# A change to a kernel

A Trainium2 kernel in raw Bass. Each change is traced through the code before it is run; then its result is given, and at the end why.

## The inputs

From the reference program:

~~~python
kernel_name = 'mk_xattn_ffn_d4_seqx_r8_e6ba6d'
~~~

The reference program's inputs, by name, type and shape:

~~~text
x: float32 [4, 256, 128]
ctx_1024: float32 [4, 512, 128]
mask_BxS2_bk0: bool [4, 512]
mask_1x1xSxS2_bk0: bool [1, 1, 256, 512]
mask_BxS2_bf1: bool [4, 512]
L0_xattn_g1: float32 [128]
L0_xattn_b1: float32 [128]
L0_xattn_g2: float32 [128]
L0_xattn_b2: float32 [128]
L0_xattn_Wq: float32 [128, 1024]
L0_xattn_Wkv: float32 [128, 2048]
L0_xattn_Wout: float32 [1024, 128]
L0_ffn_Wg: float32 [128, 8]
L0_ffn_Ws1: float32 [128, 256]
L0_ffn_Ws3: float32 [128, 256]
L0_ffn_Ws2: float32 [256, 128]
L0_ffn_We1: float32 [8, 128, 256]
L0_ffn_We3: float32 [8, 128, 256]
L0_ffn_We2: float32 [8, 256, 128]
L1_xattn_Wq: float32 [128, 128]
L1_xattn_Wk: float32 [128, 128]
L1_xattn_Wv: float32 [128, 128]
L1_xattn_Wo: float32 [128, 128]
L1_xattn_bo: float32 [128]
L1_ffn_routing_W: float32 [8, 128]
L1_ffn_expert_bias: float32 [8]
L1_ffn_sW1: float32 [128, 64]
L1_ffn_sb1: float32 [64]
L1_ffn_sW2: float32 [64, 128]
L1_ffn_sb2: float32 [128]
L1_ffn_rW1: float32 [8, 128, 64]
L1_ffn_rb1: float32 [8, 64]
L1_ffn_rW2: float32 [8, 64, 128]
L1_ffn_rb2: float32 [8, 128]
L2_xattn_Wq: float32 [128, 128]
L2_ffn_W1: float32 [8, 128, 512]
L2_ffn_b1: float32 [8, 512]
L2_ffn_W2: float32 [8, 512, 128]
L2_ffn_b2: float32 [8, 128]
L2_ffn_gate_W: float32 [128, 8]
L2_ffn_shared_W: float32 [128, 128]
L2_ffn_shared_b: float32 [128]
L2_ffn_gamma: float32 [128]
L2_ffn_beta: float32 [128]
L3_xattn_Wq: float32 [128, 128]
L3_xattn_bq: float32 [128]
L3_xattn_Wk: float32 [128, 128]
L3_xattn_bk: float32 [128]
L3_xattn_Wv: float32 [128, 128]
L3_xattn_bv: float32 [128]
L3_xattn_Wo: float32 [128, 128]
L3_xattn_bo: float32 [128]
L3_ffn_gate_w: float32 [128, 4]
L3_ffn_gate_b: float32 [4]
L3_ffn_sw1: float32 [2, 128, 512]
L3_ffn_sb1: float32 [2, 512]
L3_ffn_sw2: float32 [2, 512, 128]
L3_ffn_sb2: float32 [2, 128]
L3_ffn_rw1: float32 [4, 128, 512]
L3_ffn_rb1: float32 [4, 512]
L3_ffn_rw2: float32 [4, 512, 128]
L3_ffn_rb2: float32 [4, 128]
~~~

## The kernel

This version passes the check below. Parts that the changes do not touch are left out, as marked.

~~~python
import math
from contextlib import ExitStack
import concourse.bass as bass
from concourse import mybir
ALU = mybir.AluOpType
ACT = mybir.ActivationFunctionType
F32 = mybir.dt.float32
F32R = mybir.dt.float32r
U8 = mybir.dt.uint8
AX_X = mybir.AxisListType.X
AX_XY = mybir.AxisListType.XY
P = 128
D = 128
EPS = 1e-5
FAR = 1e30
NEVER = 3.0e38
HEADS = 16
MOE = {
# ... lines 19 to 25 left out
def build(nc, a, out):
    B, S, _ = a["x"].shape
    S2 = a["ctx_1024"].shape[1]
    NT, CT = S // P, S2 // P
    KV0 = S2 + S
    HALF = HEADS // 2
    ATT = {
# ... lines 33 to 36 left out
    with ExitStack() as ctx:
        def sb(name, shape, dt=F32):
            return ctx.enter_context(nc.sbuf_tensor(name, shape, dt))
        wq0 = sb("wq0", [P, 1024])
# ... lines 41 to 66 left out
        ident = sb("ident", [P, P])
        rowmask = sb("rowmask", [P, 2 + HEADS])
# ... lines 69 to 71 left out
        bias1 = sb("bias1", [P, NT, S2])
        bias2 = sb("bias2", [P, NT, S])
        mask1_u8 = sb("mask1_u8", [P, NT, S2], U8)
        tok = sb("tok", [P, 2, CT + NT, D])
        X = tok[:, :, CT:CT + NT, :]
        xin = sb("xin", [P, 2, NT, D])
        nrm = sb("nrm", [P, CT + NT, D])
        stats = sb("stats", [P, CT + NT, 6])
        mv = sb("mv", [P, CT + NT, 2])
        var_eps = sb("var_eps", [P, CT + NT])
        rstd = sb("rstd", [P, CT + NT])
        ctxT = sb("ctxT", [P, 2, S2])
        kvT = sb("kvT", [P, KV0])
        xnT = sb("xnT", [P, 2, S])
        mask_u8 = sb("mask_u8", [P, 2, 2, S2], U8)
        bias0 = sb("bias0", [P, KV0])
        bias3 = bias0[:, 0:S2]
        with nc.sbuf_tensor("keysT", [P, HALF, KV0], F32) as keysT, \
                nc.sbuf_tensor("qm", [P, HEADS, S], F32) as qm:
            pass
# ... lines 92 to 102 stand in the diff
        linv_wide = sb("linv_wide", [P, 2, NT, P])
        o_raw = sb("o_raw", [P, 2, S])
        oT = sb("oT", [P, HALF, S])
        hT = keysT[:, 0:4, 0:512].rearrange("p a (b c) -> p a b c", b=2)
        act_tmp = prob[:, :, 0:S]
        logit = sb("logit", [P, NT, 8])
        top8 = sb("top8", [P, NT, 8])
        cut = sb("cut", [P, NT, 8])
# ... lines 111 to 114 left out
        combT = sb("combT", [16, S])
# ... lines 116 to 121 left out
        ps = ctx.enter_context(nc.psum_tensor("ps", [P, 8, 512], F32))
# ... lines 123 to 130 left out
        names = ["bv_wide", "bv_out", "bo3", "stats", "rstd", "normed", "xT", "xnT", "x_done", "vals_zeroed", "big0_loaded", "big2_loaded", "big3_loaded", "dve_step", "pool_step", "stored", "ended"]
        for t in PHASES:
            if t[0] == "a":
                names += [t + "_" + n for n in ("proj", "ev_dve", "ev_act", "qproj", "qm", "scores", "biased", "exped",
                                                "turned", "pt_dve", "y")]
                if t != "a2":
                    names += [t + "_" + n for n in ("pt_act", "av", "o_raw", "linv", "r", "oT",
                                                    "qm_act")]
            else:
                names += [t + "_" + n for n in ("logits", "logit", "r_act", "comb", "up", "act", "down", "y_used")]
                names += ["f0_h"] if t == "f0" else [t + "_" + n for n in ("combT", "combT_sb", "b2", "r_mid")]
        names += ["f1_r_pool", "f2_sh", "f2_gl", "f2_e_stats", "f2_e_rstd"]
        s = {n: sem(n) for n in names}
        nums = sorted(x.num for x in s.values())
        assert nums == list(range(nums[0], nums[0] + len(nums)))
# ... lines 146 to 158 stand in the diff
        def before(t, r, name):
            once = {"stats": NT, "rstd": 1, "normed": NT, "xT": NT, "xnT": 1, "x_done": NT}[name]
            more = {"stats": CT + NT, "rstd": 1, "normed": CT + NT, "xT": CT, "xnT": 1}.get(name, 0)
            return once * nth(t, r) + more * min(nth(t, r), 2)
        def since(t, r, name):
            if r == 0:
                return 0
            if t == "a2":
                return {"proj": 1 + NT, "scores": NT, "biased": NT, "exped": NT, "turned": NT, "pt_dve": NT,
                        "y": NT}.get(name, 1)
            if t[0] == "a":
                nj, nch, units = len(proj_jobs(t)), HEADS // ATT[t]["hpc"], HEADS * NT
                if t != "a0" and name in ("proj", "ev_act", "ev_dve"):
                    return 8 if name == "ev_dve" else 9
# ... lines 173 to 179 stand in the diff
                    "r_act": 3 if t == "f1" else 1}.get(name, 1)
        def proj_jobs(t, r=0):
            if t == "a0":
                keys = [(hi - lo, wkv0[:, P * c:P * c + P], kvT[:, lo:hi])
                        for c in range(HALF) for lo, hi in ((0, S2), (S2, KV0))]
                return keys + [(512, kvT[:, P * k:P * k + P], wkv0[:, 1024 + 512 * j:1536 + 512 * j])
                               for k in range(KV0 // P) for j in range(2)]
            return []
        def proj_out(t, j):
            if t == "a0":
                if j < 2 * HALF:
                    lo, hi = ((0, S2), (S2, KV0))[j % 2]
# ... lines 192 to 197 stand in the diff
            return 4 + half if t == "a0" or u % 2 == 0 else 1 + 2 * half
        def expert_groups(t):
            e, n = MOE[t]["routed"], MOE[t]["shared"]
            if t == "f1":
                return [[8]] + [[i, i + 1] for i in range(0, e, 2)]
# ... lines 203 to 215 left out
        def _(sp):
            issued = {"early": 0, "rest": 0}
            def early(dst, src):
                sp.dma_start(dst, src).then_inc(w_early, 16)
                issued["early"] += 1
            def rest(dst, src):
                sp.dma_start(dst, src).then_inc(w_rest, 16)
                issued["rest"] += 1
            def col(name):
                return a[name].rearrange("(p o) -> p o", o=1)
            def load_pair(pair):
                for r in range(2):
                    one = bass.ds(2 * pair + r, 1)
                    for dst, src in (
# ... lines 230 to 234 left out
                        sp.dma_start(dst, src).then_inc(loaded, 16)
# ... lines 236 to 288 left out
            with sp.Fori(0, B // 2) as i:
                def load_big(which, dst, src):
                    sp.dma_start(dst, src).then_inc(s[which], 16)
# ... lines 292 to 298 left out
                sp.wait_ge(s["x_done"], before("f0", 1, "x_done") + NT)
# ... lines 300 to 302 left out
                sp.wait_ge(s["x_done"], before("f2", 1, "x_done") + NT)
# ... lines 304 to 307 left out
                sp.wait_ge(s["x_done"], before("a3", 1, "x_done") + NT)
                load_pair((i + 1) % (B // 2))
                for r in range(2):
                    sp.wait_ge(s["x_done"], before("f3", r, "x_done") + NT)
# ... lines 312 to 320 left out
        def _(pool):
# ... lines 322 to 332 left out
            for t in range(NT):
                nc.gpsimd.affine_select(out=bias2[:, t, :], in_=bias2[:, t, :], compare_op=ALU.is_ge, fill=-FAR,
                                        base=P * t, pattern=[[-1, S]], channel_multiplier=1).then_inc(consts_ready, 1)
# ... lines 336 to 344 left out
            with pool.Fori(0, B // 2):
                def root(mean_var, tmp, dst, signal):
# ... lines 347 to 349 left out
                    nc.gpsimd.tensor_tensor(dst, tmp, neg_half[:, 0:tmp.shape[1]], ALU.pow).then_inc(signal, 1)
                n_pool = [0]
                def ready_next(t, r):
                    n = before(t, r, "stats")
                    if t == "a0":
                        pool.wait_ge(s["stats"], n + CT + NT)
# ... lines 356 to 366 left out
                for n, (t, r) in enumerate(RUNS):
                    if (t, r) == ("f0", 0):
                        pool.wait_ge(s["x_done"], before(t, r, "x_done"))
                        nc.gpsimd.memset(vals_pad, 0.0).then_inc(s["vals_zeroed"], 1)
# ... lines 371 to 377 left out
        def _(pe):
            mm, tr = nc.tensor.matmul, nc.tensor.transpose
            pe.wait_ge(consts_ready, N_CONSTS)
            def constant_out():
                pe.wait_ge(s["bv_wide"], 1)
                pe.wait_ge(s["x_done"], before("f0", 0, "x_done"))
                for c in range(4):
                    m = mm(ps[:, 6, 0:D], vals[:, 2 + c, 0:P], wo_pad["a3"][:, c, :], start=(c == 0), stop=(c == 3))
                m.then_inc(s["bv_out"], 1)
            def turn_x(t, r):
                ready, seen = before(t, r, "normed"), before(t, r, "xnT")
                if t == "a0":
                    for k in range(CT):
                        pe.wait_ge(s["normed"], ready + k + 1)
                        tr(ps[:, 7, P * k:P * k + P], nrm[:, k, :], ident[:]).then_inc(s["xT"], 1)
                    ready += CT + NT
                    pe.wait_ge(s["xnT"], seen + 1)
                for k in range(NT):
                    pe.wait_ge(s["normed"], ready + k + 1)
                    tr(ps[:, 7, P * k:P * k + P], nrm[:, CT + k, :], ident[:]).then_inc(s["xT"], 1)
            def route(t, r):
                if t[0] == "a":
                    return
                pe.wait_ge(s["xnT"], before(t, r, "xnT") + 1)
                if t == "f0":
                    pe.wait_ge(w_rest, N_REST)
                for k in range(NT):
                    m = mm(ps[:, 7, 8 * k:8 * k + MOE[t]["routed"]], xnT[:, r, P * k:P * k + P], w_gate[t][:],
                           start=True, stop=True)
                if t == "f2":
                    for k in range(NT):
                        m = mm(ps[:, 7, S + P * k:S + P * k + P], xnT[:, r, P * k:P * k + P], w_shared2[:],
# ... lines 410 to 416 stand in the diff
                                   since(t, r, "ev_act" if k % 2 else "ev_dve") + k // 2 + 1)
                    mm(ps[:, j % 6, 0:n], lhsT, rhs, start=True, stop=True).then_inc(s[t + "_proj"], 1)
            def stacked_projections(t, r):
                for g in range(4):
                    if g == 2:
                        pe.wait_ge(s["x_done"], before(t, r, "x_done"))
                    for w, rhs in ((1, ctxT[:, r, :]), (0, xnT[:, r, :])):
                        for k in range(4):
                            m = mm(stack_out(g, w == 1)[32 * k:32 * k + 32, :], wqkv[t][:, w, 32 * g:32 * g + 32], rhs,
                                   start=True, stop=True)
                        m.then_inc(s[t + "_proj"], 1)
                pe.wait_ge(s[t + "_ev_dve"], since(t, r, "ev_dve") + 2)
# ... lines 429 to 442 stand in the diff
                if t == "a0":
                    nj = len(proj_jobs(t))
                    pe.wait_ge(s[t + "_ev_dve"], since(t, r, "ev_dve") + (nj + 1) // 2)
                    pe.wait_ge(s[t + "_ev_act"], since(t, r, "ev_act") + nj // 2)
                U = HEADS * NT
                def scores(u):
                    h, qt = unit(t, u)
                    if t == "a0":
                        pe.wait_ge(s[t + ("_qm_act" if h // 2 % 2 else "_qm")],
                                   since(t, r, "qm") + 2 * (h // 4) + h % 2 + 1)
                    else:
                        pe.wait_ge(s[t + "_ev_dve"], since(t, r, "ev_dve") + (4 if u == 1 else 2 * (h // 4) + 2))
                        pe.wait_ge(s[t + ("_qm_act" if h % 4 >= 2 else "_qm")],
                                   since(t, r, "qm") + 2 * (h // 4) + h % 2 + 1)
                    if u >= 2:
                        pe.wait_ge(s[t + "_biased"], since(t, r, "biased") + u - 1)
                    if t == "a0":
                        lhsT, kt = qm[:, h, P * qt:P * qt + P], keysT[:, h // 2, :]
                        mm(ps[:, 2 * (u % 2), 0:512], lhsT, kt[:, 0:512], start=True, stop=True)
                        m = mm(ps[:, 2 * (u % 2) + 1, 0:nk - 512], lhsT, kt[:, 512:nk], start=True, stop=True)
                    else:
                        m = mm(ps[:, 2 * (u % 2), :], qst_m[:, h, P * qt:P * qt + P], kst[:, h // 4, :],
                               start=True, stop=True)
                    m.then_inc(s[t + "_scores"], 1)
                def turn(u):
                    pe.wait_ge(s[t + "_exped"], since(t, r, "exped") + u + 1)
                    if t != "a0" and u == 0:
                        pe.wait_ge(s[t + "_ev_dve"], since(t, r, "ev_dve") + 8)
                        pe.wait_ge(s[t + "_ev_act"], since(t, r, "ev_act") + 9)
                    ago = 1 if t == "a0" else 2
                    for g in range(2):
                        if u >= ago:
                            pe.wait_ge(s[t + ("_pt_act" if g else "_pt_dve")], since(t, r, "pt_dve") + u - ago + 1)
                        for k in range(half):
                            kk = g * half + k
# ... lines 478 to 512 stand in the diff
                        route(*after)
                nch = HEADS // hpc
                wo = wo0 if t == "a0" else wo_pad[t]
                pe.wait_ge(s[t + "_oT"], since(t, r, "oT") + nch)
                for qt in range(NT):
                    for c in range(nch):
                        m = mm(ps[:, 6, P * qt:P * qt + P], oT[:, c, P * qt:P * qt + P], wo[:, c, :],
                               start=(c == 0), stop=(c == nch - 1))
                    m.then_inc(s[t + "_y"], 1)
            def attention2(r, after):
                t = "a2"
                pe.wait_ge(s["x_done"], before(t, r, "x_done"))
                mm(ps[:, 0, 0:S], wq2[:], ctxT[:, r, 0:S], start=True, stop=True).then_inc(s[t + "_proj"], 1)
                for k in range(NT):
                    mm(ps[:, 1, P * k:P * k + P], ctxT[:, r, P * k:P * k + P], wq2[:], start=True, stop=True) \
                        .then_inc(s[t + "_proj"], 1)
                mm(ps[:, 6, 0:S], wq2[:], xnT[:, r, :], start=True, stop=True).then_inc(s[t + "_qproj"], 1)
                pe.wait_ge(s[t + "_qm"], since(t, r, "qm") + 1)
                pe.wait_ge(s[t + "_ev_dve"], since(t, r, "ev_dve") + 1)
                pe.wait_ge(s[t + "_ev_act"], since(t, r, "ev_act") + 1)
                for qt in range(NT):
                    mm(ps[:, 2 + qt, 0:S], qm[:, 0, P * qt:P * qt + P], keysT[:, 0, 0:S], start=True, stop=True) \
                        .then_inc(s[t + "_scores"], 1)
                turn_x(*after)
                for qt in range(NT):
                    pe.wait_ge(s[t + "_exped"], since(t, r, "exped") + qt + 1)
                    for k in range(qt + 1):
                        m = tr(ps[:, 4 + qt, P * k:P * k + P], prob[:, qt, P * k:P * k + P], ident[:])
                    m.then_inc(s[t + "_turned"], 1)
                route(*after)
                for qt in range(NT):
                    pe.wait_ge(s[t + "_pt_dve"], since(t, r, "pt_dve") + qt + 1)
# ... lines 545 to 548 left out
            def mixture(t, r, after):
                cfg = MOE[t]
                ne, nch = cfg["routed"] + cfg["shared"], cfg["chunks"]
# ... lines 552 to 556 left out
                units = [(g, c) for g in range(len(groups)) for c in range(nch)]
# ... lines 558 to 572 left out
                def down(g):
                    pe.wait_ge(s[t + ("_h" if t == "f0" else "_act")], since(t, r, "up") + nch * (g + 1))
                    for i, e in enumerate(groups[g]):
# ... lines 576 to 578 left out
                        elif r == 1 and t == "f0":
                            pe.wait_ge(s["x_done"], before(t, r, "x_done"))
# ... lines 581 to 589 left out
                def turn_weights():
                    pe.wait_ge(s["x_done"], before(t, r, "x_done"))
# ... lines 592 to 616 left out
            with pe.Fori(0, B // 2):
                turn_x(*RUNS[0])
                for n, (t, r) in enumerate(RUNS):
                    after = RUNS[n + 1] if n + 1 < len(RUNS) else None
                    if n and RUNS[n - 1][0][0] == "f" and t[0] == "a":
                        pe.wait_ge(s["x_done"], before(t, r, "x_done"))
# ... lines 623 to 625 left out
                    if t[0] == "f":
                        mixture(t, r, after)
                        continue
                    pe.wait_ge(s["xnT"], before(t, r, "xnT") + (2 if t == "a0" else 1))
                    if t == "a2":
                        attention2(r, after)
                        continue
# ... lines 633 to 639 stand in the diff
                iteration_end(pe, "pe")
        @block.scalar
        def _(act):
            f = nc.scalar.activation
            def attention(t, r, after):
                nk, hpc = ATT[t]["nk"], ATT[t]["hpc"]
                half = nk // P // 2
                U = HEADS * NT
                def exps(u):
                    act.wait_ge(s[t + "_biased"], since(t, r, "biased") + u + 1)
                    p = prob[:, u % 4, 0:nk]
                    h, qt = unit(t, u)
# ... lines 652 to 662 stand in the diff
                    act.wait_ge(s[t + "_r"], since(t, r, "r") + c + 1)
# ... lines 664 to 674 stand in the diff
                        exps(i)
                    if after and i == 18:
                        ready_tokens(*after)
                    if after and i == (U + 4 if after[0] == "f1" else 27):
                        ready_router(*after)
            def stacked(t, g, keys):
                j = 1 if keys else 0
                dst, src = (kst if keys else qst)[:, g, :], stack_out(g, keys)
                if t == "a3":
                    ins = f(dst, src, ACT.Identity, bias=bqk3_split[:, j, g:g + 1], scale=split[:, j:j + 1])
                else:
                    ins = f(dst, src, ACT.Copy, scale=split[:, j:j + 1])
                ins.then_inc(s[t + "_ev_act"], 1)
            def stacked_queries(t, r, h):
                act.wait_ge(s[t + "_ev_dve"], since(t, r, "ev_dve") + 2 * (h // 4) + 2)
                f(qst_m[:, h, :], qst[:, h // 4, :], ACT.Copy, scale=lane8[:, h % 4:h % 4 + 1]) \
                    .then_inc(s[t + "_qm_act"], 1)
            def ready_tokens(t, r):
                n = before(t, r, "xT")
                if t == "a0":
                    act.wait_ge(w_early, N_EARLY)
                    act.wait_ge(s["xT"], n + CT + NT)
                    if r == 1:
                        act.wait_ge(s["a0_qproj"], HALF)
                    f(kvT[:, S2:KV0], ps[:, 7, 0:S], ACT.Identity, bias=gb0[:, 3:4], scale=gb0[:, 2:3]) \
# ... lines 700 to 702 left out
                nc.scalar.copy(xnT[:, r, :], ps[:, 7, 0:S]).then_inc(s["xnT"], 1)
            def ready_router(t, r):
                if t == "f0":
                    act.wait_ge(s[t + "_logit"], since(t, r, "logit") + 1)
                    f(rt[1][:], logit[:], ACT.Exp, scale=-1.0).then_inc(s[t + "_r_act"], 1)
                elif t == "f1":
# ... lines 709 to 711 left out
                    f(rt[1][:], rt[1][:], ACT.Exp, scale=-1.0).then_inc(s[t + "_r_act"], 1)
# ... lines 713 to 720 left out
            def mixture(t, r, after):
                groups, nch = expert_groups(t), MOE[t]["chunks"]
                for u in range(len(groups) * nch):
                    if after and u == 3 * nch:
                        ready_tokens(*after)
                    if after and t != "f1" and u == (5 * nch if t == "f0" else 4 * nch + nch // 2):
                        ready_router(*after)
                    e, c = groups[u // nch][0], u % nch
                    act.wait_ge(s[t + "_up"], since(t, r, "up") + u + 1)
                    h = hT[:, u % 8 // 2, u % 2, :]
                    if t == "f0":
                        if u >= 4:
                            act.wait_ge(s[t + "_h"], since(t, r, "h") + u - 3)
                        f(act_tmp[:, u % 4, :], ps[:, u % 4, 0:S], ACT.Silu).then_inc(s[t + "_act"], 1)
                        continue
                    if u >= 8:
                        act.wait_ge(s[t + "_down"], since(t, r, "down") + down_before(t, u))
                    col = e // 2 if t == "f1" else e * nch + c
                    f(h, ps[:, u % 4, 0:S], {"f1": ACT.Silu, "f2": ACT.Gelu, "f3": ACT.Relu}[t],
# ... lines 740 to 742 left out
            with act.Fori(0, B // 2):
                ready_tokens(*RUNS[0])
                for n, (t, r) in enumerate(RUNS):
                    after = RUNS[n + 1] if n + 1 < len(RUNS) else None
                    if t[0] == "f":
                        mixture(t, r, after)
                        continue
# ... lines 750 to 769 stand in the diff
                            f(p, p, ACT.Exp, bias=negmax[:, qt:qt + 1], scale=-1.0, accum_out=lsum[:, 0, qt:qt + 1]) \
                                .then_inc(s[t + "_exped"], 1)
# ... lines 772 to 777 stand in the diff
                            stacked(t, j // 2, j % 2 == 0)
                        for h in (2, 3):
                            stacked_queries(t, r, h)
                        if t == "a1":
                            act.wait_ge(s["vals_zeroed"], 1)
                        act.wait_ge(s[t + "_proj"], since(t, r, "proj") + 9)
                        nc.scalar.copy(vals_pad[:, :, :, 0:8], ps[:, 4, :].rearrange("p (k h i) -> p k h i", k=CT, i=8)) \
                            .then_inc(s[t + "_ev_act"], 1)
                        attention(t, r, after)
                iteration_end(act, "act")
        @block.vector
        def _(dve):
# ... lines 790 to 795 left out
            def spread(src, lo, hi):
                for k in range(lo, hi):
                    ins = v.bn_stats(stats[:, k, :], src[:, k, :])
# ... lines 799 to 801 left out
            def normed(src, lo, hi, n_rstd):
                dve.wait_ge(s["rstd"], n_rstd)
                for k in range(lo, hi):
                    v.tensor_scalar(nrm[:, k, :], src[:, k, :], mv[:, k, 0:1], rstd[:, k:k + 1], ALU.subtract, ALU.mult) \
                        .then_inc(s["normed"], 1)
            def ready_spread(t, r):
                if nth(t, r) >= 2:
                    dve.wait_ge(s["x_done"], NT * (nth(t, r) - 1))
                dve.wait_ge(s["xT"], before(t, r, "xT"))
# ... lines 811 to 814 left out
            def ready_normed(t, r):
# ... lines 816 to 819 left out
                normed(tok[:, r], 0, CT + NT, n + 1)
                dve.wait_ge(s["normed"], m + CT + NT)
                spread(nrm, CT, CT + NT)
            def ready_normed_twice(t, r):
                if t == "a0":
                    normed(nrm, CT, CT + NT, before(t, r, "rstd") + 2)
            def ready_context(t, r):
                if t != "a0":
                    return
                dve.wait_ge(w_early, N_EARLY)
                dve.wait_ge(s["xT"], before(t, r, "xT") + CT)
                if r == 1:
                    dve.wait_ge(s["a0_qproj"], HALF)
                v.tensor_scalar(kvT[:, 0:S2], ps[:, 7, 0:S2], gb0[:, 0:1], gb0[:, 1:2], ALU.mult, ALU.add) \
                    .then_inc(s["xnT"], 1)
            def attention(t, r, after):
                nk, hpc, rows, scale = (ATT[t][x] for x in ("nk", "hpc", "rows", "scale"))
                half = nk // P // 2
                U = HEADS * NT
                def add_bias(u):
                    dve.wait_ge(s[t + "_scores"], since(t, r, "scores") + u + 1)
                    if u >= 4:
                        dve.wait_ge(s[t + "_turned"], since(t, r, "turned") + 2 * (u - 3))
                    b = 2 * (u % 2)
                    sc = ps[:, b:b + 2, :].rearrange("p b n -> p (b n)")[:, 0:nk]
                    bias = {"a0": bias0[:], "a1": bias1[:, unit(t, u)[1], :], "a3": bias3[:]}[t]
                    v.tensor_tensor_reduce(out=prob[:, u % 4, 0:nk], in0=sc, in1=bias, scale=-scale, scalar=NEVER,
# ... lines 847 to 857 stand in the diff
                    dve.wait_ge(s[t + "_exped"], since(t, r, "exped") + NT * hpc * (c + 1))
                    hs = slice(hpc * c, hpc * c + hpc)
                    link(v.reciprocal(linv[:, hs, :], lsum[:, hs, :]))
                    if c >= 2:
                        dve.wait_ge(s[t + "_r"], since(t, r, "r") + c - 1)
                    for qt in range(NT):
                        ins = v.tensor_copy(linv_wide[:, c % 2, qt, :].rearrange("p (h r) -> p h r", h=hpc),
                                            linv[:, hs, qt:qt + 1].broadcast_to([P, hpc, rows]))
                    ins.then_inc(s[t + "_linv"], 1)
                def scale_out(c):
                    dve.wait_ge(s[t + "_r"], since(t, r, "r") + c + 1)
# ... lines 869 to 879 stand in the diff
                        stacked_queries(t, r, 4 * (i // 8 + 1) + i % 8 // 2)
                    if after and i == 8:
                        ready_spread(*after)
                    if after and i == 11:
                        ready_normed(*after)
# ... lines 885 to 892 left out
                    if 3 <= i < U + 3:
                        copy_turned(i - 3)
                if t != "a0":
# ... lines 896 to 898 left out
                for k in range(NT):
                    v.tensor_tensor(X[:, r, k, :], X[:, r, k, :], ps[:, 6, P * k:P * k + P], ALU.add) \
                        .then_inc(s["x_done"], 1)
                if after and after[0] == "f1":
                    ready_weights(*after)
            def stacked(t, r, g, keys):
                j = 1 if keys else 0
                dst, src = (kst if keys else qst)[:, g, :], stack_out(g, keys)
                dve.wait_ge(s[t + "_ev_act"], since(t, r, "ev_act") + 2 * g + 2 - j)
# ... lines 908 to 912 left out
                ins.then_inc(s[t + "_ev_dve"], 1)
            def stacked_queries(t, r, h):
                dve.wait_ge(s[t + "_ev_dve"], since(t, r, "ev_dve") + 2 * (h // 4) + 2)
                v.tensor_scalar(qst_m[:, h, :], qst[:, h // 4, :], lane8[:, h % 4:h % 4 + 1], None, ALU.mult) \
                    .then_inc(s[t + "_qm"], 1)
            def attention2(r, after):
                t = "a2"
                ready_spread(*after)
                dve.wait_ge(s[t + "_proj"], since(t, r, "proj") + 1)
                v.tensor_copy(keysT[:, 0, 0:S], ps[:, 0, 0:S]).then_inc(s[t + "_ev_dve"], 1)
                dve.wait_ge(s[t + "_qproj"], since(t, r, "qproj") + 1)
                v.tensor_copy(qm[:, 0, :], ps[:, 6, 0:S]).then_inc(s[t + "_qm"], 1)
                ready_normed(*after)
                for qt in range(NT):
                    dve.wait_ge(s[t + "_scores"], since(t, r, "scores") + qt + 1)
                    v.tensor_tensor_reduce(out=prob[:, qt, 0:S], in0=ps[:, 2 + qt, 0:S], in1=bias2[:, qt, :],
                                           scale=-float(D ** -0.5), scalar=NEVER, op0=ALU.add, op1=ALU.min,
                                           accum_out=negmax[:, qt:qt + 1]).then_inc(s[t + "_biased"], 1)
                for qt in range(NT):
                    dve.wait_ge(s[t + "_turned"], since(t, r, "turned") + qt + 1)
                    n = P * (qt + 1)
                    v.tensor_copy(probT[:, NT * qt:NT * qt + qt + 1, :], ps[:, 4 + qt, 0:n].rearrange("p (k q) -> p k q", q=P)) \
                        .then_inc(s[t + "_pt_dve"], 1)
# ... lines 936 to 938 left out
                for qt in range(NT):
                    dve.wait_ge(s[t + "_y"], since(t, r, "y") + NT)
                    v.scalar_tensor_tensor(out=X[:, r, qt, :], in0=ps[:, 6, P * qt:P * qt + P], scalar=linv[:, 0, qt:qt + 1],
                                           in1=X[:, r, qt, :], op0=ALU.mult, op1=ALU.add).then_inc(s["x_done"], 1)
# ... lines 943 to 976 left out
            def ready_weights(t, r):
# ... lines 978 to 991 left out
                if t == "f1":
                    v.tensor_tensor(comb[:, r, :, 0:E], rt[3][:, :, 0:E], rt[0][:, :, 0:E], ALU.mult).then_inc(s[t + "_comb"], 1)
# ... lines 994 to 1016 left out
            def mixture(t, r, after):
                groups, nch = expert_groups(t), MOE[t]["chunks"]
# ... lines 1019 to 1029 left out
                def add_expert(n, e):
                    dve.wait_ge(s[t + "_down"], since(t, r, "down") + n + 1)
                    for k in range(NT):
# ... lines 1033 to 1035 left out
                        v.scalar_tensor_tensor(out=total[:, k, :], in0=ps[:, 4 + n % 2, P * k:P * k + P],
                                               scalar=comb[:, r, k, e:e + 1], in1=total[:, k, :], op0=ALU.mult,
                                               op1=ALU.add).then_inc(s["x_done" if last else t + "_y_used"], 1)
                def turned_weights():
                    dve.wait_ge(s[t + "_combT"], since(t, r, "combT") + 1)
                    v.tensor_copy(combT[0:ne, :], ps[0:ne, 6, 0:S]).then_inc(s[t + "_combT_sb"], 1)
# ... lines 1042 to 1068 left out
                for k in range(NT):
# ... lines 1070 to 1072 left out
                    else:
                        ins.then_inc(s["x_done"], 1)
                if t == "f2":
# ... lines 1076 to 1081 left out
                    for k in range(NT):
                        ins = v.tensor_scalar(acc[:, k, :], acc[:, k, :], end_mv[:, k, 0:1], end_rstd[:, k:k + 1],
                                              ALU.subtract, ALU.mult)
                    for j, op in ((1, ALU.mult), (2, ALU.add)):
# ... lines 1086 to 1089 left out
                    for k in range(NT):
                        v.tensor_tensor(X[:, r, k, :], X[:, r, k, :], acc[:, k, :], ALU.add).then_inc(s["x_done"], 1)
            with dve.Fori(0, B // 2):
# ... lines 1093 to 1100 left out
                for n, (t, r) in enumerate(RUNS):
                    after = RUNS[n + 1] if n + 1 < len(RUNS) else None
                    dve.wait_ge(s["x_done"], before(t, r, "x_done"))
                    if t == "f0":
                        dve.wait_ge(w_rest, N_REST)
                    if t[0] == "f":
                        mixture(t, r, after)
                        continue
                    if t == "a2":
                        attention2(r, after)
# ... lines 1111 to 1126 stand in the diff
                            stacked(t, r, g, False)
                            if g == 0:
                                stacked_queries(t, r, 0)
                                stacked_queries(t, r, 1)
                    attention(t, r, after)
                iteration_end(dve, "dve")
# ... lines 1133 to 1159 left out
~~~

## The check

Each version is built for the chip and then run in the instruction-level simulator with its race detector on. The run must end, and the outputs must be finite and agree with the reference within bounds. A version can fail by a data race, a semaphore race, a deadlock, NaN or inf, wrong values, a read of memory that it has not written, or a refusal by the build. The simulator fills memory that was never written with NaN and refuses most reads of bytes that still belong to an earlier tile.

## Change 1, to the kernel above

~~~diff
--- before.py
+++ after.py
@@ -92,11 +92,12 @@
         kst = sb("kst", [P, 4, S2], F32R)
         qst = sb("qst", [P, 4, S], F32R)
         qst_m = sb("qst_m", [P, HEADS, S], F32R)
-        room = sb("room", [P, HALF * KV0 + HEADS * S - 4 * S2 - 4 * S - HEADS * S])
+        probT_more = sb("probT_more", [P, HALF * KV0 - 4 * S2 - 4 * S]).ap().rearrange("p (s k q) -> p s k q", s=3, k=CT)
         vals = sb("vals", [P, 6, 1024])
         vals_pad = vals[:, 0:2, :].rearrange("p a b -> p (a b)").rearrange("p (k h r) -> p k h r", k=CT, h=HEADS)
         prob = sb("prob", [P, 4, KV0])
         probT = sb("probT", [P, 24, P])
+        probT_heads = probT[:].rearrange("p (s k t) q -> p s k (t q)", s=3, k=CT)
         negmax = sb("negmax", [P, HEADS * NT])
         lsum = sb("lsum", [P, HEADS, NT])
         linv = sb("linv", [P, HEADS, NT])
@@ -146,13 +147,27 @@
         block = ctx.enter_context(nc.Block())
         def unit(t, u):
             c, rest = divmod(u, NT * ATT[t]["hpc"])
-            qt, j = divmod(rest, ATT[t]["hpc"])
+            if t == "a0":
+                qt, j = divmod(rest, ATT[t]["hpc"])
+            else:
+                j, qt = divmod(rest, NT)
             return c * ATT[t]["hpc"] + j, qt
-        def turned_at(t, u):
-            n = ATT[t]["nk"] // P
+        def turned_at(u):
+            n = KV0 // P
             return u % (24 // n) * n
+        def turned_head(h):
+            return (probT_heads if h % 6 < 3 else probT_more)[:, h % 3]
+        def turned_to(t, u, half):
+            n = ATT[t]["nk"] // P // 2
+            if t == "a0":
+                return probT[:, turned_at(u) + half * n:turned_at(u) + half * n + n, :]
+            h, qt = unit(t, u)
+            return turned_head(h)[:, half * n:half * n + n, P * qt:P * qt + P]
         def contracted(t, u):
-            old = u - 24 // (ATT[t]["nk"] // P)
+            if t == "a0":
+                old = u - 24 // (KV0 // P)
+                return old // ATT[t]["hpc"] + 1 if old >= 0 else 0
+            old = unit(t, u)[0] - 6
             return old // ATT[t]["hpc"] + 1 if old >= 0 else 0
         def nth(t, r):
             return RUNS.index((t, r))
@@ -173,7 +188,7 @@
                 return {"proj": nj, "ev_dve": (nj + 1) // 2, "ev_act": nj // 2, "qproj": HALF,
                         "qm": HALF, "qm_act": HALF, "scores": units,
                         "biased": units, "exped": units, "turned": 2 * units, "pt_dve": units, "pt_act": units,
-                        "av": units // ATT[t]["hpc"], "y": NT}.get(name, nch)
+                        "av": HEADS * NT // 2 if t == "a0" else nch, "y": NT}.get(name, nch)
             groups = expert_groups(t)
             ne, units = first_of(groups, len(groups)), len(groups) * MOE[t]["chunks"]
             return {"up": units, "act": units, "h": units, "down": ne, "y_used": NT * (ne - (t == "f0")),
@@ -192,6 +207,13 @@
                     return keysT[:, j // 2, lo:hi], ps[:, j % 6, 0:hi - lo]
                 k, half = (j - 2 * HALF) // 2, j % 2
                 return vals[:, k, 512 * half:512 * half + 512], ps[:, j % 6, :]
+        def proj_order():
+            order = []
+            for j in range(len(proj_jobs("a0"))):
+                order.append(("kv", j))
+                if j % 3 == 2 and j // 3 < HALF:
+                    order.append(("q", j // 3))
+            return order
         def stack_out(g, keys):
             return ps[:, (0, 2, 1, 3)[g], :] if keys else ps[:, 4 + g, 0:S]
         def turned_bank(t, u, half):
@@ -410,7 +432,17 @@
                                start=True, stop=True)
                 m.then_inc(s[t + "_logits"], 1)
             def projections(t, r):
-                for j, (n, lhsT, rhs) in enumerate(proj_jobs(t, r)):
+                jobs = proj_jobs(t, r)
+                if nth(t, r):
+                    pe.wait_ge(s["x_done"], before(t, r, "x_done"))
+                for kind, j in proj_order():
+                    if kind == "q":
+                        if j >= 2:
+                            pe.wait_ge(s[t + ("_qm_act" if j % 2 else "_qm")], since(t, r, "qm") + 2 * (j // 2))
+                        mm(ps[:, 6 + j % 2, 0:S], wq0[:, P * j:P * j + P], kvT[:, S2:KV0], start=True, stop=True) \
+                            .then_inc(s[t + "_qproj"], 1)
+                        continue
+                    n, lhsT, rhs = jobs[j]
                     if j >= 6:
                         k = j - 6
                         pe.wait_ge(s[t + ("_ev_act" if k % 2 else "_ev_dve")],
@@ -429,14 +461,6 @@
                 for k in range(CT):
                     m = mm(ps[:, 4, P * k:P * k + P], ctxT[:, r, P * k:P * k + P], wqkv[t][:, 2, :], start=True, stop=True)
                 m.then_inc(s[t + "_proj"], 1)
-            def q_projection(t, r):
-                if nth(t, r):
-                    pe.wait_ge(s["x_done"], before(t, r, "x_done"))
-                for c in range(HALF):
-                    if c >= 2:
-                        pe.wait_ge(s[t + ("_qm_act" if c % 2 else "_qm")], since(t, r, "qm") + 2 * (c // 2))
-                    mm(ps[:, 6 + c % 2, 0:S], wq0[:, P * c:P * c + P], kvT[:, S2:KV0], start=True, stop=True) \
-                        .then_inc(s[t + "_qproj"], 1)
             def attention(t, r, after):
                 nk, hpc, rows = ATT[t]["nk"], ATT[t]["hpc"], ATT[t]["rows"]
                 half = nk // P // 2
@@ -478,35 +502,54 @@
                             m = tr(ps[:, turned_bank(t, u, g), P * k:P * k + P], prob[:, u % 4, P * kk:P * kk + P],
                                    ident[:])
                         m.then_inc(s[t + "_turned"], 1)
+                def spread_inverses(c):
+                    pe.wait_ge(s[t + "_linv"], since(t, r, "linv") + c + 1)
+                    for q in range(NT):
+                        m = tr(ps[:, 6, S + P * q:S + P * q + P], linv_wide[:, c % 2, q, :], ident[:])
+                    m.then_inc(s[t + "_r"], 1)
                 def av(g):
                     (c, qt), units = divmod(g, NT), range(hpc * g, hpc * g + hpc)
                     pe.wait_ge(s[t + "_pt_dve"], since(t, r, "pt_dve") + units[-1] + 1)
                     pe.wait_ge(s[t + "_pt_act"], since(t, r, "pt_act") + units[-1] + 1)
                     if g == 0:
-                        if t == "a0":
-                            pe.wait_ge(s[t + "_qm"], since(t, r, "qm") + HEADS // 2)
-                            pe.wait_ge(s[t + "_qm_act"], since(t, r, "qm_act") + HEADS // 2)
+                        pe.wait_ge(s[t + "_qm"], since(t, r, "qm") + HEADS // 2)
+                        pe.wait_ge(s[t + "_qm_act"], since(t, r, "qm_act") + HEADS // 2)
                     if qt == 0 and c >= 1:
                         pe.wait_ge(s[t + "_oT"], since(t, r, "oT") + c)
                     for k in range(nk // P):
                         for j, u in enumerate(units):
                             h = hpc * c + j
-                            val = vals[:, k, 64 * h:64 * h + 64] if t == "a0" else vals_pad[:, k, h, :]
-                            m = mm(ps[rows * j:rows * j + rows, 6, P * qt:P * qt + P], val,
-                                   probT[:, turned_at(t, u) + k, :], start=(k == 0), stop=(k == nk // P - 1))
+                            m = mm(ps[rows * j:rows * j + rows, 6, P * qt:P * qt + P], vals[:, k, 64 * h:64 * h + 64],
+                                   probT[:, turned_at(u) + k, :], start=(k == 0), stop=(k == nk // P - 1))
                     m.then_inc(s[t + "_av"], 1)
                     if qt == NT - 1:
-                        pe.wait_ge(s[t + "_linv"], since(t, r, "linv") + c + 1)
-                        for q in range(NT):
-                            m = tr(ps[:, 6, S + P * q:S + P * q + P], linv_wide[:, c % 2, q, :], ident[:])
-                        m.then_inc(s[t + "_r"], 1)
+                        spread_inverses(c)
+                def av_both(c, key_tiles):
+                    if key_tiles[0] == 0:
+                        pe.wait_ge(s[t + "_pt_dve"], since(t, r, "pt_dve") + NT * hpc * (c + 1))
+                        pe.wait_ge(s[t + "_pt_act"], since(t, r, "pt_act") + NT * hpc * (c + 1))
+                        if c >= 1:
+                            pe.wait_ge(s[t + "_oT"], since(t, r, "oT") + c)
+                    for k in key_tiles:
+                        for j in range(hpc):
+                            h = hpc * c + j
+                            m = mm(ps[rows * j:rows * j + rows, 6, 0:S], vals_pad[:, k, h, :], turned_head(h)[:, k, :],
+                                   start=(k == 0), stop=(k == CT - 1))
+                    if key_tiles[-1] == CT - 1:
+                        m.then_inc(s[t + "_av"], 1)
+                        spread_inverses(c)
                 for i in range(U + 5):
                     if i < U:
                         scores(i)
                     if 3 <= i < U + 3:
                         turn(i - 3)
-                    if i >= 5 and (i - 5) % hpc == hpc - 1:
-                        av((i - 5) // hpc)
+                    if t == "a0":
+                        if i >= 5 and (i - 5) % hpc == hpc - 1:
+                            av((i - 5) // hpc)
+                    elif i == U + 4:
+                        av_both(HEADS // hpc - 1, range(CT))
+                    elif i >= 12 and (i - 12) % 8 < 3:
+                        av_both((i - 12) // 8, ([0, 1], [2], [3])[(i - 12) % 8])
                     if after and i == 17:
                         turn_x(*after)
                     if after and i == 25:
@@ -633,7 +676,6 @@
                     if t == "a0":
                         pe.wait_ge(w_early, N_EARLY)
                         projections(t, r)
-                        q_projection(t, r)
                     else:
                         stacked_projections(t, r)
                     attention(t, r, after)
@@ -652,11 +694,10 @@
                     f(p, p, ACT.Exp, bias=negmax[:, u:u + 1], scale=-1.0, accum_out=lsum[:, h, qt:qt + 1]) \
                         .then_inc(s[t + "_exped"], 1)
                 def copy_turned(u):
-                    at = turned_at(t, u)
                     act.wait_ge(s[t + "_turned"], since(t, r, "turned") + 2 * u + 2)
                     if contracted(t, u):
                         act.wait_ge(s[t + "_av"], since(t, r, "av") + contracted(t, u))
-                    nc.scalar.copy(probT[:, at + half:at + 2 * half, :],
+                    nc.scalar.copy(turned_to(t, u, 1),
                                    ps[:, turned_bank(t, u, 1), 0:half * P].rearrange("p (k q) -> p k q", q=P)) \
                         .then_inc(s[t + "_pt_act"], 1)
                 def copy_out(c):
@@ -664,11 +705,12 @@
                     if c >= 2:
                         act.wait_ge(s[t + "_oT"], since(t, r, "oT") + c - 1)
                     nc.scalar.copy(o_raw[:, c % 2, :], ps[:, 6, 0:S]).then_inc(s[t + "_o_raw"], 1)
-                for i in range(U + 7):
+                lag = 6 if t == "a0" else 8
+                for i in range(U + lag + 1):
                     if t != "a0" and i % 8 in (1, 3) and i < 24:
                         stacked_queries(t, r, 4 * (i // 8 + 1) + 2 + i % 8 // 2)
-                    if i >= 6 and (i - 6) % (NT * hpc) == NT * hpc - 1 and (i - 6) // (NT * hpc) < HEADS // hpc:
-                        copy_out((i - 6) // (NT * hpc))
+                    if i >= lag and (i - lag) % (NT * hpc) == NT * hpc - 1:
+                        copy_out((i - lag) // (NT * hpc))
                     if 3 <= i < U + 3:
                         copy_turned(i - 3)
                     if i < U:
@@ -750,20 +792,6 @@
                     if t == "a2":
                         act.wait_ge(s[t + "_proj"], since(t, r, "proj") + 1 + NT)
                         nc.scalar.copy(vals[:, 2, 0:S], ps[:, 1, 0:S]).then_inc(s[t + "_ev_act"], 1)
-                    elif t == "a0":
-                        nj = len(proj_jobs(t))
-                        for j in range(1, nj, 2):
-                            act.wait_ge(s[t + "_proj"], since(t, r, "proj") + j + 1)
-                            dst, src = proj_out(t, j)
-                            nc.scalar.copy(dst, src).then_inc(s[t + "_ev_act"], 1)
-                    if t == "a0":
-                        for c in range(1, HALF, 2):
-                            act.wait_ge(s[t + "_qproj"], since(t, r, "qproj") + c + 1)
-                            for j in range(2):
-                                f(qm[:, 2 * c + j, :], ps[:, 7, 0:S], ACT.Copy, scale=rowmask[:, j:j + 1]) \
-                                    .then_inc(s[t + "_qm_act"], 1)
-                        attention(t, r, after)
-                    elif t == "a2":
                         for qt in range(NT):
                             act.wait_ge(s[t + "_biased"], since(t, r, "biased") + qt + 1)
                             p = prob[:, qt, 0:S]
@@ -772,6 +800,20 @@
                             if qt == 0:
                                 ready_tokens(*after)
                         ready_router(*after)
+                    elif t == "a0":
+                        for kind, j in proj_order():
+                            if j % 2 == 0:
+                                continue
+                            if kind == "kv":
+                                act.wait_ge(s[t + "_proj"], since(t, r, "proj") + j + 1)
+                                dst, src = proj_out(t, j)
+                                nc.scalar.copy(dst, src).then_inc(s[t + "_ev_act"], 1)
+                            else:
+                                act.wait_ge(s[t + "_qproj"], since(t, r, "qproj") + j + 1)
+                                for k in range(2):
+                                    f(qm[:, 2 * j + k, :], ps[:, 7, 0:S], ACT.Copy, scale=rowmask[:, k:k + 1]) \
+                                        .then_inc(s[t + "_qm_act"], 1)
+                        attention(t, r, after)
                     else:
                         for j in range(8):
                             act.wait_ge(s[t + "_proj"], since(t, r, "proj") + j + 1)
@@ -847,11 +889,10 @@
                                            op0=ALU.add, op1=ALU.min, accum_out=negmax[:, u:u + 1]) \
                         .then_inc(s[t + "_biased"], 1)
                 def copy_turned(u):
-                    at = turned_at(t, u)
                     dve.wait_ge(s[t + "_turned"], since(t, r, "turned") + 2 * u + 1)
                     if contracted(t, u):
                         dve.wait_ge(s[t + "_av"], since(t, r, "av") + contracted(t, u))
-                    v.tensor_copy(probT[:, at:at + half, :],
+                    v.tensor_copy(turned_to(t, u, 0),
                                   ps[:, turned_bank(t, u, 0), 0:half * P].rearrange("p (k q) -> p k q", q=P)) \
                         .then_inc(s[t + "_pt_dve"], 1)
                 def inverse(c):
@@ -869,11 +910,12 @@
                     dve.wait_ge(s[t + "_o_raw"], since(t, r, "o_raw") + c + 1)
                     v.tensor_tensor(oT[:, c, :], o_raw[:, c % 2, :], ps[:, 6, S:2 * S], ALU.mult).then_inc(s[t + "_oT"], 1)
                 w = NT * hpc
-                for i in range(U + 8):
+                lag = 7 if t == "a0" else 9
+                for i in range(U + lag + 1):
                     if i >= 4 and (i - 4) % w == w - 1 and (i - 4) // w < HEADS // hpc:
                         inverse((i - 4) // w)
-                    if i >= 7 and (i - 7) % w == w - 1 and (i - 7) // w < HEADS // hpc:
-                        scale_out((i - 7) // w)
+                    if i >= lag and (i - lag) % w == w - 1:
+                        scale_out((i - lag) // w)
                     if i < U:
                         add_bias(i)
                     if t != "a0" and i % 8 in (1, 3) and i < 24:
@@ -1111,16 +1153,19 @@
                         continue
                     if t != "a1":
                         v.tensor_scalar(bias0[:, 0:S2], mask_u8[:, r, 0 if t == "a0" else 1, :], -1.0, FAR, ALU.add, ALU.mult)
-                    for j in range(0, len(proj_jobs(t)), 2):
-                        dve.wait_ge(s[t + "_proj"], since(t, r, "proj") + j + 1)
-                        dst, src = proj_out(t, j)
-                        v.tensor_copy(dst, src).then_inc(s[t + "_ev_dve"], 1)
                     if t == "a0":
-                        for c in range(0, HALF, 2):
-                            dve.wait_ge(s[t + "_qproj"], since(t, r, "qproj") + c + 1)
-                            for j in range(2):
-                                v.tensor_scalar(qm[:, 2 * c + j, :], ps[:, 6, 0:S], rowmask[:, j:j + 1], None, ALU.mult) \
-                                    .then_inc(s[t + "_qm"], 1)
+                        for kind, j in proj_order():
+                            if j % 2:
+                                continue
+                            if kind == "kv":
+                                dve.wait_ge(s[t + "_proj"], since(t, r, "proj") + j + 1)
+                                dst, src = proj_out(t, j)
+                                v.tensor_copy(dst, src).then_inc(s[t + "_ev_dve"], 1)
+                            else:
+                                dve.wait_ge(s[t + "_qproj"], since(t, r, "qproj") + j + 1)
+                                for k in range(2):
+                                    v.tensor_scalar(qm[:, 2 * j + k, :], ps[:, 6, 0:S], rowmask[:, k:k + 1], None, ALU.mult) \
+                                        .then_inc(s[t + "_qm"], 1)
                     else:
                         for g in range(4):
                             stacked(t, r, g, True)
~~~

### Trace

1. Hunks in order.
   - Buffers: `room` becomes `probT_more` `[P, s=3, k=4, q]`, and `probT_heads` is a view of `probT`.
   - `unit` becomes head-major for a1/a3. `turned_head`, `turned_to` and `contracted` give a ring of six head slots.
   - `since` for `av` becomes `nch` outside a0, and `proj_order` is new.
   - PE: `projections` absorbs `q_projection` (banks 6 and 7). `spread_inverses` is split out. `av_both` replaces `av` for a1/a3 (bank 6, `_av`, `_r`).
   - ACT and DVE: `copy_turned` uses `turned_to`, the `copy_out`/`scale_out` lags change, and a0 evacuation follows `proj_order`.

2. Shapes. `ps[:, 2 * (u % 2), :]` is filled by `kst` rows of width S2, and `vals_pad` must split 2048 = CT·16·r. With S2=512, CT=4, r=32; the a0 score split and `ps[:, 6, S:2 * S]` fit S=256, NT=2, KV0=768. For a1/a3 the stacking of four heads gives hpc=4, rows=32, nch=4. `probT_more` holds 8·768−2048−1024 = 3072 floats = 3·4·256, so the rearrange is exact. The old `room` was 6144+4096−2048−1024−4096 = 3072, so space does not grow. `probT` has 24 = 3·4·2 tiles, and merging `(t q)` joins adjacent 128-element tiles into 256 contiguous floats.

3. Does `probT_more` lie on live data? It follows `kst`, `qst` and `qst_m` over the freed `keysT`/`qm` range. That puts it at float 7168 to 10240, which is `qm` heads 4 to 15. `hT` ends at 3·768+512 = 2816, and a2 touches `keysT[:, 0]` and `qm[:, 0]` (6144 to 6400). Only a0 uses the shared heads. The a0 reads are PE scores, and a1's first copy waits on `a1_turned`, incremented by PE later; the skill's TensorE page says MATMULs start and complete in program order. In the other direction, a0 writes `qm` after `a0_qproj`, which follows a3's last `av_both` on PE. Closed.

4. Head order. For a1, u = 2h+qt: u=0 is (0,0), u=1 is (0,1), u=8 is (4,0), u=31 is (15,1). Does `4 if u == 1` still serve? Its purpose is bank 2, holding stacked keys g=1, and the bank depends on u and not on h. The wait of 4 still covers that bank. Head 4 is wanted at u=8, and DVE makes it at i=1; ACT makes head 6 at i=1 for u=12. Later groups have the same lead. `negmax[:, u]`, `lsum[:, h, qt]` and `bias1[:, unit(t, u)[1], :]` all use the same map. `inverse(c)` waits for `exped` 8(c+1), covering heads 4c to 4c+3 at both qt. Closed.

5. Ring reuse. `turned_head(h)`: h=0..2 use `probT_heads`, 3..5 use `probT_more`, and head 6 returns to slot 0. `contracted` gives 1 for h=6..9, 2 for h=10..13 and 3 for h=14,15, which are exactly the chunks holding heads h−6. `_av` is now one increment per chunk, 4 per run, matching `since` = nch. DVE writes k=0,1 and ACT writes k=2,3 at columns 128·qt; destination and source are both `[P,2,128]`. `av_both` waits for both `pt` counters at 8(c+1), so every read byte has been written. Closed for WAR and RAW.

6. Could the tight ring deadlock? PE issues `av_both(0)` in pieces at i=12, 13, 14; chunk 1 at 20 to 22; chunk 2 at 28 to 30; chunk 3 whole at i=36, because `i == U + 4` is tested first.
   - First reuse: u=12 is turned at i=15, and its copy needs `av` 1, completed at i=14. PE first needs that copy at i=17, in `turn(14)`.
   - Middle: u=20 turns at i=23 and needs av 2, done at i=22.
   - Last: u=28 turns at i=31 and needs av 3, done at i=30.
   - Data for each chunk: `turn(7)` is at i=10, before 12; `turn(31)` is at i=34, before 36.
   
   No cycle appears.

7. Chunk output chain. DVE runs `inverse` at i=11, 19, 27, 35. PE's `spread_inverses(0)` at i=14 waits on linv 1, which is available. ACT with lag 8 runs `copy_out` at i=15, 23, 31, 39. DVE with lag 9 runs `scale_out` at 16, 24, 32, 40. `av_both(1)` at PE i=20 waits for oT 1, from DVE i=16, which needs nothing later than PE i=15 and ACT i=15. The end is `y` waiting for oT 4, from DVE i=40, inside `range(U + lag + 1)` = 0..41; ACT's range ends at 40.
   
   The dropped bound `< HEADS // hpc`: a0 ACT fires at 9, 13, ..., 37 (c=0..7) with last i=38; a0 DVE at 10, ..., 38 with last i=39. No ninth chunk arises.

8. Is bank 6 spoiled while the group is open from i=12 to 14? The PE work between goes to banks 0, 2 (scores) and 1, 3, 4, 5 (turns). `turn_x` at i=17 and `route` at i=25 use bank 7. Four heads sit on rows 0, 32, 64, 96, so each `start=(k == 0)` clears its own quadrant; the skill's PSUM page makes the zero region bank × written quadrants. The transposes into columns 256 to 511 do clear bits for the whole bank, but only after k=3 has ended every group. ACT reads after `_r`, DVE after `_o_raw`, and the next chunk starts after `_oT`, so no two engines share the bank unordered. Closed.

9. a0 interleave. The order is kv0, kv1, kv2, q0, kv3, kv4, kv5, q1, ..., kv23, q7, kv24..27: 28 kv and 8 q. PE, DVE (even) and ACT (odd) each follow that one order. kv6 waits for ev of kv0. q2 waits for `_qm` 2, made by q0. q3 waits for `_qm_act` 2, made by q1. Every wait points backwards, so there is no cycle. DVE makes heads 0, 1, 4, 5, ...; for h=4 the score wait is 3, correct.
   
   q1 now writes bank 7 early. The wait `xnT` + 2 ahead of `projections` means both transposed inputs have been read out of it. q0 writes bank 6 early; the `x_done` wait moved to the head of `projections`, so the previous run's DVE additions have finished.

10. One guard changed meaning: `s["a0_qproj"], HALF` used to imply that all kv matmuls were done before r=1 overwrote `kvT`. Now kv24..27 follow q7 and read `kvT[:, 512:768]`, which ACT's `ready_tokens` rewrites. Is that a race? ACT calls it at i=18 of attention, after its own evacuation of kv27 waited on `proj` 28, and the `xT` wait follows PE's i=17. Ordered. `ready_context` overwrites 0:512, last read by kv23, before q7. Closed.

11. Removed pieces: `q_projection` and its call both go. In a1/a3 `proj_jobs` was empty, so the moved DVE loop loses nothing there. The ACT branch keeps a2's body intact. `av` drops its inner a0 test, but it is now called only for a0. For `av_both`, `vals_pad` is covered by `turn(0)`'s wait on `ev_act` 9. Lines 885 to 892 are left out; they are unchanged and their DVE loop only became longer.

12. Forecast: no fault found. The riskiest new access is head 6 overwriting head 0's slot, closed by `contracted` giving `av` 1 before the copy. Next is the weakened `a0_qproj` guard, closed by ACT's `proj` 28 wait. Residual risk lies in the unprinted lines and the `.ap()` form. The version should pass.

Verdict before the run: it passes the check (chance of passing: 90 in 100).

### Result

The version passed the check.

## Why change 1 passed

A near version deadlocked:

~~~text
DeadlockException: Deadlock detected!
simulate(): machine quiescent with 48 timeline(s) still parked — deadlock:
  core 0 I-149: parked on SemWait { wait: SyncWait { sync_type: semaphore, id: 119, ant_name: Some("x_done"), wait_mode: sem_ge_imm, wait_value: Some(24), wait_reg: None }, receive_overhead_ns: 0 }
  core 0 I-309: parked on SemWait { wait: SyncWait { sync_type: semaphore, id: 114, ant_name: Some("stats"), wait_mode: sem_ge_imm, wait_value: Some(34), wait_reg: None }, receive_overhead_ns: 35 }
[cut]
~~~

From that version to this one:

~~~diff
--- before.py
+++ after.py
@@ -793,4 +793,12 @@
                         act.wait_ge(s[t + "_proj"], since(t, r, "proj") + 1 + NT)
                         nc.scalar.copy(vals[:, 2, 0:S], ps[:, 1, 0:S]).then_inc(s[t + "_ev_act"], 1)
+                        for qt in range(NT):
+                            act.wait_ge(s[t + "_biased"], since(t, r, "biased") + qt + 1)
+                            p = prob[:, qt, 0:S]
+                            f(p, p, ACT.Exp, bias=negmax[:, qt:qt + 1], scale=-1.0, accum_out=lsum[:, 0, qt:qt + 1]) \
+                                .then_inc(s[t + "_exped"], 1)
+                            if qt == 0:
+                                ready_tokens(*after)
+                        ready_router(*after)
                     elif t == "a0":
                         for kind, j in proj_order():
@@ -807,13 +815,4 @@
                                         .then_inc(s[t + "_qm_act"], 1)
                         attention(t, r, after)
-                    elif t == "a2":
-                        for qt in range(NT):
-                            act.wait_ge(s[t + "_biased"], since(t, r, "biased") + qt + 1)
-                            p = prob[:, qt, 0:S]
-                            f(p, p, ACT.Exp, bias=negmax[:, qt:qt + 1], scale=-1.0, accum_out=lsum[:, 0, qt:qt + 1]) \
-                                .then_inc(s[t + "_exped"], 1)
-                            if qt == 0:
-                                ready_tokens(*after)
-                        ready_router(*after)
                     else:
                         for j in range(8):
~~~

The easiest place to break was ACT's per-phase dispatch, which the change merges from two `if` chains into one. The `if t == "a2":` branch must hold the copy into `vals[:, 2, 0:S]`, both exps that increment `a2_exped`, `ready_tokens(*after)` and `ready_router(*after)`. In the passing version it does.

The near version left those exps under a second `elif t == "a2":` in the same chain. The first a2 test always wins, so that branch is never traced. PE's `attention2` still waits on `since(t, r, "exped") + qt + 1`, and no instruction supplies the increment. The tokens and router work for the next run vanish with it, and with PE held at its `exped` wait `x_done` stops growing. The two printed waits, `x_done` at 24 and `stats` at 34, are likely downstream of this; the message never names `exped`, and the list is cut. In the kernel before the change, a separate second `if` chain made its `elif t == "a2":` reachable. The rule comes from the code: one chain runs one arm.

The other risks close by count. Head 6 reuses head 0's slot only after `contracted` requires `_av` 1. The a1/a3 pieces run at i=12 to 14, 20 to 22, 28 to 30 and 36, before the copies that need them can block PE. Projection waits point backwards in `proj_order`.

The trace in hindsight. The forecast was right. No step of it fails. Steps 5 and 6 decided the six-slot ring, steps 9 and 10 the interleaved a0 projections; the recounted trips, offsets and semaphore values agree with the code. Step 11 met the place that the near version broke, with "keeps a2's body intact", but gave it half a line and did not say which waits depend on it. The result settles, for the simulator, the doubts left over the `.ap()` form and the unprinted lines 885 to 892, which step 11 passed over as unchanged. No chip run is shown.

To carry over. When two if/elif chains on the same phase name are merged into one, check that no test occurs twice and that each phase's arm still issues every increment its other engines wait for.
